# A change to a kernel

A Trainium2 kernel in raw Bass for eight cores. Each change is traced through the code before it is run; then its result is given, and at the end why.

## The inputs

The reference program's inputs, by name, type and shape, before any split over the cores:

~~~text
L0_attn_x: float32 [4, 4096, 1024]
L0_attn_A_ssm: float32 [1024, 16]
L0_attn_B_ssm: float32 [1024, 16]
L0_attn_C_ssm: float32 [1024, 16]
L0_attn_D_ssm: float32 [1024]
L0_attn_scale1: float32 [1024]
L0_attn_scale2: float32 [1024]
L0_attn_w1: float32 [1024, 4096]
L0_attn_b1: float32 [4096]
L0_attn_w2: float32 [4096, 1024]
L0_attn_b2: float32 [1024]
L0_ffn_g_shared: float32 [1024]
L0_ffn_W1_s: float32 [2, 1024, 4096]
L0_ffn_b1_s: float32 [2, 4096]
L0_ffn_W2_s: float32 [2, 4096, 1024]
L0_ffn_b2_s: float32 [2, 1024]
L0_ffn_g_routed: float32 [1024]
L0_ffn_W1_r: float32 [8, 1024, 4096]
L0_ffn_b1_r: float32 [8, 4096]
L0_ffn_W2_r: float32 [8, 4096, 1024]
L0_ffn_b2_r: float32 [8, 1024]
L0_ffn_centroids: float32 [1024, 8]
~~~

## The kernel

This version passes the check below. Parts that the changes do not touch are left out, as marked.

~~~python
import contextlib
import numpy as np
import ml_dtypes
import concourse.bass as bass
import concourse.mybir as mybir
from concourse.bass_utils import run_bass_kernel_spmd
F32 = mybir.dt.float32
BF16 = mybir.dt.bfloat16
AF = mybir.ActivationFunctionType
ALU = mybir.AluOpType
AX = mybir.AxisListType
D = 1024
G = 8
NS = 16
HID = 4096
NH = HID // 128
NER, NES = 8, 2
EPS_LN = 1e-5
EPS_RMS = 1e-6
EPS_FFN = 1.1920929e-7
TT = 512
# ... lines 22 to 24 left out
NI = len(SLOTS)
T0 = [sum(SLOTS[:i]) for i in range(NI + 1)]
NPT = T0[NI]
BT = 512
NSLOT = 8
# ... lines 30 to 32 left out
CB = 64
NG4 = 32
def build_program(NT=4):
    TC = NT * TT
    NC = TC // CL
    NTG = TC // 128
    nc = bass.Bass("TRN2", target_bir_lowering=False)
    dr = {}
    def din(name, shape, dt=F32):
        dr[name] = nc.dram_tensor(name, list(shape), dt, kind="ExternalInput")
# ... lines 43 to 81 left out
    xs_d = nc.dram_tensor("xs_d", [NPT * 128, D], BF16, kind="Internal")
# ... lines 83 to 88 left out
    with es:
        def sbt(name, shape, dt=F32):
            return es.enter_context(nc.sbuf_tensor(name, list(shape), dt))
        def sem(name):
            return es.enter_context(nc.semaphore(name))
        XB = sbt("XB", (128, 2 * G * TC))
        BIG = XB[:, 0:G * TC]
        XR = XB[:, G * TC:2 * G * TC]
        MXS = sbt("MXS", (128, 8192))
        SCR = sbt("SCR", (128, 9536))
        COEF = sbt("COEF", (128, 320))
        IDXH = sbt("IDXH", (128, NI * 8))
        BIA = sbt("BIA", (128, (1 + NES) * NH))
        B1T = sbt("B1T", (128, 2 * NH))
        B2ROW = sbt("B2ROW", (128, D))
        CENT = sbt("CENT", (128, G * NER))
        IOT = sbt("IOT", (128, 96))
        IDE = sbt("IDE", (128, 128))
        IDB = sbt("IDB", (128, 128), BF16)
# ... lines 108 to 110 left out
        ps = [es.enter_context(nc.psum_tensor(f"ps{i}", [128, TT], F32))
# ... lines 112 to 115 left out
        st_z = [sem(f"st_z{i}") for i in range(4)]
        ld_zx = sem("ld_zx")
        ld_b2a = sem("ld_b2a")
        ld_ring = [sem(f"ld_ring{i}") for i in range(NSLOT)]
        ld_b2s = sem("ld_b2s")
        zero_xs = sem("zero_xs")
# ... lines 122 to 129 left out
        dve_done = sem("dve_done")
        AT = {}
# ... lines 132 to 135 left out
        act_norm = sem("act_norm")
# ... lines 137 to 140 left out
        act_x = sem("act_x")
        act_st4 = sem("act_st4")
        act_acc = sem("act_acc")
        act_sig = sem("act_sig")
        act_u = sem("act_u")
# ... lines 146 to 149 left out
        pe_v = sem("pe_v")
        pe_y = sem("pe_y")
        pe_zs = sem("pe_zs")
# ... lines 153 to 159 stand in the diff
        pe_u2 = sem("pe_u2")
        pe_tr = sem("pe_tr")
        pe_r1 = sem("pe_r1")
# ... lines 163 to 188 left out
        ABc = B2ROW[:, 256:512]
        RR = B2ROW[:, 512:640]
        INV = B2ROW[:, 640:768]
        MS = B2ROW[:, 768:896]
# ... lines 193 to 199 stand in the diff
                "p (c g) -> p c g", g=32)
        def Te(g):
            o = (g % 16) * 128
            return SCR[:, o:o + 128]
# ... lines 204 to 224 left out
        xn_bf = MXS[:, :].bitcast(BF16)
        xn_v = xn_bf.rearrange("p (dg t) -> p dg t", t=TC)
        def cv8(i):
            return COEF[:, 280 + i * G:280 + (i + 1) * G]
        MVB = 8192 + 1208
        R8 = [SCR[:, 8192 + 128 * i:8192 + 128 * (i + 1)] for i in range(7)]
        LG, SG, M1, M2, EX, TQ, CU = R8
        MB = SCR[:, 9088:9152].bitcast(BF16)
        MV = SCR[:, 9152:9184]
        ST6 = SCR[:, 9184:9208]
# ... lines 235 to 239 left out
        CS8 = SCR[:, 9464:9472]
# ... lines 241 to 256 left out
        def over_e(col, e=8):
            return col.unsqueeze(2).broadcast_to(
                [col.shape[0], col.shape[1], e])
# ... lines 260 to 270 left out
        uh_all = XR[:, 0:8192].bitcast(BF16)
        uh_all = XR[:, 0:8192].bitcast(BF16)
        hR = XR[:, 0:8192].bitcast(BF16)
        hF = XR[:, 0:4096].bitcast(BF16)
# ... lines 275 to 281 stand in the diff
        ygat = [[XR[:, (2 * a + b) * 1024:(2 * a + b + 1) * 1024]
                 for b in range(2)] for a in range(4)]
        MEAN = MV.rearrange("p (g c) -> p g c", c=2)[:, :, 0]
        VAR = MV.rearrange("p (g c) -> p g c", c=2)[:, :, 1]
        def uh(tg):
            return uh_all[:, tg * 1024:(tg + 1) * 1024]
        def acc(tg, dmh=None):
            if dmh is None:
                return BIG[:, tg * 1024:(tg + 1) * 1024]
            return BIG[:, tg * 1024 + dmh * 512:tg * 1024 + (dmh + 1) * 512]
        def ystage(s_):
            return XR[:, 8192 + s_ * 512:8192 + (s_ + 1) * 512]
        def ring(j):
            o = (j % NSLOT) * 1024
            return SCR[:, o:o + 1024].bitcast(BF16)
        def chunk(u, kind):
            return u * 4 + kind + (0 if u < NUA else NI * 32)
# ... lines 299 to 304 stand in the diff
        NCONST = 11
        DC_N = 40
        @block.vector
        def _(vector):
            n = [0]
            def done(ins, *key):
                ins.then_inc(dve_done, 1)
                n[0] += 1
                if key:
                    AT[key] = n[0]
            def own():
                vector.wait_ge(dve_done, n[0])
            def tt_(out, a, c, op, *key):
                own()
                done(vector.tensor_tensor(out, a, c, op), *key)
            def ts_(out, a, s1, s2, op0, op1, *key):
                own()
                done(vector.tensor_scalar(out, a, s1, s2, op0, op1), *key)
            def stt_(out, a, s, c, op0, op1, *key):
                own()
                done(vector.scalar_tensor_tensor(out, a, s, c, op0, op1),
                     *key)
# ... lines 327 to 357 left out
            for sb in range(4):
                c0 = sb * CB
                mu, va, ve, rs, qv, nt = [
                    t[:, c0:c0 + CB] for t in (MU, VAR_, VE_, RS_, QV_, NT2)]
                aa, ab = AAc[:, c0:c0 + CB], ABc[:, c0:c0 + CB]
                b0 = 2 * (sb % 2)
# ... lines 364 to 385 left out
                if sb >= 2:
                    own()
                    done(vector.reciprocal(
                        RR[:, (sb - 2) * CB:(sb - 1) * CB], qv))
                own()
                for c in range(c0, c0 + DC_N):
# ... lines 392 to 397 stand in the diff
                o = 4096 + (k % 2) * 512
                done(vector.tensor_tensor(
                    SCR[:, o:o + 512].rearrange("p (g q n) -> p g q n",
                                                q=G, n=NS),
# ... lines 402 to 438 left out
            for blk in range(17):
# ... lines 440 to 445 left out
                if blk > 0:
                    tb = blk - 1
                    vector.wait_ge(pe_mt, tb + 1)
                    done(vector.tensor_tensor(
                        xn_v[:, :, tb * 128:(tb + 1) * 128].rearrange(
                            "p q (c i) -> p q c i", i=CL),
                        ps_bf(4 + tb % 4).rearrange(
# ... lines 453 to 532 stand in the diff
            tt_(LG, LG, TQ, ALU.subtract)
            tt_(g3(LG), g3(LG), over_e(RS), ALU.mult, "lg")
# ... lines 535 to 574 left out
            done(vector.tensor_copy(
                BS8, CU.rearrange("p (e g) -> p e g", e=8)[:, :, NTG - 1]))
# ... lines 577 to 585 stand in the diff
            done(vector.reduce_sum(
                NB8, TQ.rearrange("p (e k) -> p e k", e=8), AX.X))
            for i in sorted(range(NI), key=lambda i: -SLOTS[i]):
# ... lines 589 to 595 left out
                tt_(TQ[:, 0:8], TQ[:, 0:8], TIE, ALU.add)
                own()
                done(vector.max(TQ[:, 8:16], TQ[:, 0:8]))
# ... lines 599 to 604 stand in the diff
            done(vector.memset(RST, 1.0))
            own()
# ... lines 607 to 619 left out
            stt_(IDX.rearrange("p (b c) -> p b c", c=NCH), over_e(EID, NCH),
                 float(NCH * 128), over_g(CI, NI), ALU.mult, ALU.add)
            stt_(IDH.rearrange("p (b c) -> p b c", c=8), over_e(EID, 8),
                 float(8 * 128), over_g(CI[:, 0:8], NI), ALU.mult, ALU.add)
# ... lines 624 to 629 stand in the diff
                own()
                done(vector.reduce_sum(PF, g3(TQ), AX.X))
                tt_(gs_(PA), over_e(PF, NI), over_g(LO15, NTG), ALU.subtract)
# ... lines 633 to 636 left out
                tt_(gs_(PA), gs_(PA), over_g(BASE, NTG), ALU.add)
                tt_(PA, PA, PB, ALU.mult)
                own()
# ... lines 640 to 652 stand in the diff
                    vector.wait_ge(pe_tr, T0[i] + tt + 1)
                    bank = (4 if i == 0 else 4 - 4 * ((i - 1) % 2)) + tt
# ... lines 655 to 660 left out
            for i in range(NI):
# ... lines 662 to 665 left out
                for dmh in range(2):
                    vector.wait_ge(pe_r2, i * 16 + dmh * 8 + 8)
# ... lines 668 to 690 left out
        def _(scalar):
            scalar.wait_ge(dve_done, AT[("const",)])
            scalar.wait_ge(ld_ssm, NSSM * 16)
            scalar.activation(Vc, Ac, AF.Exp).then_inc(act_set, 1)
            scalar.activation(Wc, Ac, AF.Exp, scale=-1.0
                              ).then_inc(act_set, 1)
            scalar.activation(T1, At, AF.Exp).then_inc(act_set, 1)
# ... lines 698 to 700 left out
            scalar.activation(Tc, Ac, AF.Exp).then_inc(act_set, 1)
            scalar.wait_ge(dve_done, AT[("lat",)])
            scalar.wait_ge(act_set, 4)
            scalar.activation(At, T1, AF.Exp).then_inc(act_set, 1)
            scalar.activation(dA16, T1, AF.Exp, scale=float(CL)
                              ).then_inc(act_set, 1)
            scalar.activation(Vc, Ac, AF.Exp, scale=J15).then_inc(act_set, 1)
            scalar.wait_ge(dve_done, AT[("ema",)])
            for i in range(CL):
                scalar.activation(Wc[:, i * 128:(i + 1) * 128], T1, AF.Exp,
                                  scale=float(i + 1)).then_inc(act_set, 1)
# ... lines 712 to 716 left out
            for sb in range(4):
# ... lines 718 to 726 left out
                ve, rs, qv = [t[:, c0:c0 + CB] for t in (VE_, RS_, QV_)]
                scalar.wait_ge(dve_done, AT[("ve0", sb)])
                scalar.activation(rs, ve, AF.Ln).then_inc(act_st, 1)
# ... lines 730 to 739 left out
                for c in range(c0 + DC_N, c0 + CB):
                    scalar.activation(
                        XBc[:, c, :], XBc[:, c, :], AF.Identity,
                        bias=ABc[:, c:c + 1], scale=AAc[:, c:c + 1]
                        ).then_inc(act_norm, 1)
# ... lines 745 to 779 left out
            scalar.activation(INV, MS, AF.Ln, scale=1.0 / D, bias=EPS_RMS
                              ).then_inc(act_inv, 1)
            scalar.wait_ge(act_inv, 1)
# ... lines 783 to 841 stand in the diff
                base = 4 * (i % 2)
                scalar.wait_ge(ld_b1[i % 2], 16 * (i // 2 + 1))
                for hsub in range(NH):
                    scalar.wait_ge(pe_r1, i * NH + hsub + 1)
                    scalar.activation(
                        hR[:, hsub * BT:hsub * BT + 128 * SLOTS[i]],
                        ps[base + hsub % 4][:, 0:128 * SLOTS[i]], AF.Gelu,
                        bias=B1T[:, (i % 2) * NH + hsub:
                                 (i % 2) * NH + hsub + 1]
                        ).then_inc(act_r, 1)
            for s_ in range(4):
                scalar.wait_ge(st_y[s_], 16 * ((2 * NPT + 3 - s_) // 4))
# ... lines 854 to 856 left out
        def _(tensor):
            tensor.wait_ge(ld_ssm, NSSM * 16)
            tensor.wait_ge(dve_done, AT[("kv",)])
            for i in range(CL):
                ins = tensor.matmul(
                    ps[4 + i // 4][:, (i % 4) * 128:(i % 4 + 1) * 128],
                    SHIFT[:, i * 128:(i + 1) * 128], KV, start=True, stop=True)
                if i % 4 == 3:
                    ins.then_inc(pe_tc, 1)
            for sb in range(4):
                c0 = sb * CB
                b0 = 2 * (sb % 2)
# ... lines 869 to 871 left out
                for m in range(16):
                    ins = tensor.matmul(
# ... lines 874 to 876 left out
                ins.then_inc(pe_sum, 1)
                for s_ in range(4):
                    tensor.wait_ge(act_sq, 4 * sb + s_ + 1)
                    for m in range(4):
                        ins = tensor.matmul(
# ... lines 882 to 885 left out
                    ins.then_inc(pe_sq, 1)
            def to_states(k):
                tensor.wait_ge(dve_done, AT[("ve", k)])
                if k >= 2:
                    tensor.wait_ge(dve_done, AT[("scan", k - 2)])
                for gi in range(4):
                    g = 4 * k + gi
                    ins = tensor.matmul(
# ... lines 894 to 896 left out
                ins.then_inc(pe_v, 1)
# ... lines 898 to 901 left out
            tensor.wait_ge(dve_done, AT[("norm", 3)])
            tensor.wait_ge(act_norm, 4 * (CB - DC_N))
            tensor.wait_ge(act_tc, 4)
            to_states(0)
            for k in range(NG4):
# ... lines 907 to 912 left out
                for gi in range(4):
# ... lines 914 to 917 left out
                    ins = tensor.matmul(y, We(g), Sb(g)[:, 127:255],
                                        start=False, stop=True)
                ins.then_inc(pe_y, 1)
                if k >= 2:
                    sum_squares(k - 2)
            sum_squares(NG4 - 2)
# ... lines 924 to 930 stand in the diff
                    tensor.wait_ge(dve_done, AT[("mT", blk - 4)])
                for c in range(8):
                    ins = tensor.transpose(
                        ps_bf(4 + blk % 4)[:, c * 128:(c + 1) * 128],
# ... lines 935 to 1041 stand in the diff
                for tt in range(SLOTS[i]):
                    for dg in range(G):
                        ins = tensor.transpose(
# ... lines 1045 to 1047 left out
                    ins.then_inc(pe_tr, 1)
            tensor.wait_ge(dve_done, AT[("u2", NUA * 32 - 1)])
            tensor.wait_ge(act_u, NUA * 16)
            transposes(0, 4)
            for i in range(NI):
# ... lines 1053 to 1058 left out
                for hc in range(NCH):
                    j = j0 + hc
                    tensor.wait_ge(ld_ring[j % NSLOT], 16 * (j // NSLOT + 1))
                    w1c = ring(j)
                    for hs in range(2):
                        hsub = hc * 2 + hs
                        if hsub >= 4:
                            tensor.wait_ge(act_r, i * NH + hsub - 3)
                        last = None
                        for dg in range(G):
                            last = tensor.matmul(
# ... lines 1070 to 1075 left out
                        last.then_inc(pe_r1, 1)
# ... lines 1077 to 1084 left out
                for dmh in range(2):
                    bank = other if dmh == 0 else base
                    if dmh == 1:
                        tensor.wait_ge(act_r, (i + 1) * NH)
                    for h4 in range(8):
                        j = j0 + NCH + dmh * 8 + h4
                        tensor.wait_ge(ld_ring[j % NSLOT],
                                       16 * (j // NSLOT + 1))
                        w2c = ring(j)
                        last = None
                        for hq in range(4):
                            hsub = h4 * 4 + hq
                            if dmh == 0:
                                tensor.wait_ge(act_r, i * NH + hsub + 1)
                            for tt in range(SLOTS[i]):
                                last = tensor.matmul(
# ... lines 1101 to 1105 left out
                        last.then_inc(pe_r2, 1)
            tensor.wait_ge(dve_done, AT[("y", NI - 1, 1)])
            tensor.wait_ge(act_r, NI * NH)
# ... lines 1109 to 1111 left out
        def _(gpsimd):
# ... lines 1113 to 1137 left out
            def freed(j):
                jr = j - NUA * 4
                if jr < 0 or jr >= NI * 32:
# ... lines 1141 to 1147 stand in the diff
                    i, kind = jr // 32, jr % 32
                    if kind < NCH:
                        gpsimd.wait_ge(pe_r1, i * NH + (kind + 1) * 2)
                    else:
                        gpsimd.wait_ge(pe_r2, i * 16 + kind - NCH + 1)
            def put_rows():
                gpsimd.wait_ge(dve_done, AT[("idx",)])
                gpsimd.wait_ge(zero_xs, 16 * NPT)
# ... lines 1156 to 1163 left out
            def load_unit(u):
                e, c = u // 8, u % 8
                for kind in range(4):
# ... lines 1167 to 1175 left out
                    gpsimd.dma_start(out=ring(j),
                                     in_=src[ch * 128:(ch + 1) * 128, :]
                                     ).then_inc(ld_ring[j % NSLOT], 16)
                    if u >= 2:
# ... lines 1180 to 1186 stand in the diff
            for i in range(NI):
                j0 = NUA * 4 + i * 32
                if i >= 2:
                    gpsimd.wait_ge(act_r, (i - 1) * NH)
# ... lines 1191 to 1196 left out
                for hc in range(NCH):
                    j = j0 + hc
                    freed(j - NSLOT)
                    gpsimd.indirect_dma_start(
# ... lines 1201 to 1207 left out
                        ).then_inc(ld_ring[j % NSLOT], 16)
                if i == 0:
                    gpsimd.wait_ge(dve_done, AT[("acc0", NTG - 1)])
# ... lines 1211 to 1217 left out
                for kk in range(NCH):
                    j = j0 + NCH + kk
                    freed(j - NSLOT)
                    gpsimd.indirect_dma_start(
# ... lines 1222 to 1224 left out
                        ).then_inc(ld_ring[j % NSLOT], 16)
            for u in range(NUA, NU):
                load_unit(u)
            for s_ in range(4):
                gpsimd.wait_ge(st_y[s_], 16 * ((2 * NPT + 3 - s_) // 4))
# ... lines 1230 to 1240 left out
        def _(sync):
            def put_y(i):
                for dmh in range(2):
                    for tt in range(SLOTS[i]):
                        k = 2 * T0[i] + dmh * SLOTS[i] + tt
                        r0 = (T0[i] + tt) * 128
                        sync.wait_ge(dve_done, AT[("y", i, dmh)]
# ... lines 1248 to 1266 left out
            for sb in range(4):
                src = dr["xp" if sb < 2 else "x"]
                lo = (sb % 2) * CB
                for q in range(G):
                    sync.dma_start(
                        out=chunks(sb // 2, q, lo, lo + CB),
                        in_=rows(src, q, lo, lo + CB)).then_inc(ld_x[sb], 16)
            for dst, src in [
# ... lines 1275 to 1280 left out
                    (cv8(1), dr["s2_r"][:, :]),
                    (cv8(3), dr["gs_r"][:, :]),
                    (cv8(4), dr["gr_r"][:, :]),
# ... lines 1284 to 1289 stand in the diff
                    sync.dma_start(
# ... lines 1291 to 1304 stand in the diff
                            "p (t d) -> p t d", d=D),
# ... lines 1306 to 1320 stand in the diff
                           ).then_inc(ld_b2s, 16)
            sync.wait_ge(put_xs, 2 * NTG * 16)
# ... lines 1323 to 1335 left out
            for tg in range(NTG):
                sync.wait_ge(dve_done, AT[("u2", NU * 32 - 16 + tg)])
                sync.dma_start(
                    out=out_h[tg * 128:(tg + 1) * 128, :],
                    in_=acc(tg)).then_inc(st_out, 16)
            sync.wait_ge(st_out, 16 * NTG)
# ... lines 1342 to 1420 left out
    TC = 2048
    NT = TC // TT
    x = np.asarray(inputs["L0_attn_x"], np.float32)
    shared = _prep_shared(inputs)
    zeros = np.zeros((TC, D), np.float32)
# ... lines 1426 to 1436 left out
~~~

## The check

Each version is built for the chip and then run in the instruction-level simulator with its race detector on. The run must end, and the outputs must be finite and agree with the reference within bounds. A version can fail by a data race, a semaphore race, a deadlock, NaN or inf, wrong values, a read of memory that it has not written, or a refusal by the build. The simulator fills memory that was never written with NaN and refuses most reads of bytes that still belong to an earlier tile.

## Change 1, to the kernel above

~~~diff
--- before.py
+++ after.py
@@ -153,7 +153,6 @@
         pe_mt = sem("pe_mt")
         pe_xt = sem("pe_xt")
         pe_lg = sem("pe_lg")
-        pe_cs = sem("pe_cs")
         pe_ut = sem("pe_ut")
         pe_rk = sem("pe_rk")
         pe_u1 = sem("pe_u1")
@@ -193,7 +192,8 @@
         XBc = XB[:, :].rearrange("p (c g) -> p c g", g=128)
         XRc = XR.rearrange("p (c g) -> p c g", g=128)
         mbf = BIG[:, 0:8192].bitcast(BF16)
-        ZER = SCR[:, 8192:9216]
+        B2A = SCR[:, 8192:9216]
+        ZER = B2ROW[:, 0:512]
         def sqx(i):
             o = 6144 + (i % 2) * 1024
             return MXS[:, o:o + 1024].bitcast(BF16).rearrange(
@@ -275,7 +275,7 @@
         hS = XR[:, 8192:12288].bitcast(BF16)
         xs_sb = XR[:, 12288:14336].bitcast(BF16)
         B2T = XR[:, 12288:13312]
-        XT = [XR[:, 8192:9216], XR[:, 9216:10240]]
+        XT = [XR[:, 13312:14336], XR[:, 14336:15360]]
         ZX = XR[:, 4096:12288]
         xgT = [XR[:, 14336:16384].bitcast(BF16),
                XR[:, 10240:12288].bitcast(BF16)]
@@ -299,6 +299,11 @@
         def ps_bf(i):
             return ps[i][:, :].bitcast(BF16)
         NF = 8
+        def order2(u):
+            parts = ([range(4), range(4, NTG)] if u == NF - 1
+                     else [range(NTG)])
+            return [(dmh, tg) for ts in parts for dmh in range(2)
+                    for tg in ts]
         NU = NF + NES * 8
         NUA = NU - 2
         NSSM = 13
@@ -392,6 +397,9 @@
                     done(vector.tensor_scalar(
                         XBc[:, c, :], XBc[:, c, :], AAc[:, c:c + 1],
                         ABc[:, c:c + 1], ALU.mult, ALU.add), "norm", sb)
+            vector.wait_ge(act_norm, 4 * (CB - DC_N))
+            own()
+            done(vector.memset(ZER, 0.0), "zeros")
             def expand_v(k):
                 if k >= 2:
                     vector.wait_ge(pe_v, k - 1)
@@ -453,80 +461,108 @@
                             "p (c q i) -> p q c i", q=G, i=CL),
                         cv8(1).unsqueeze(2).unsqueeze(3).broadcast_to(
                             [128, G, 8, CL]), ALU.mult), "mT", tb)
-            done(vector.memset(ZER, 0.0), "zeros")
             def unit(u):
-                if 2 <= u < 6:
-                    vector.wait_ge(ld_zx, 32 * (u - 1))
+                if 4 <= u < 8:
+                    vector.wait_ge(ld_zx, 32 * (u - 3))
                     own()
                     for zx in range(2):
                         for t in range(4):
-                            tg = (u - 2) * 4 + t
+                            tg = (u - 4) * 4 + t
                             o = zx * 4096 + t * 1024
                             done(vector.tensor_tensor(
                                 acc(tg), acc(tg), ZX[:, o:o + 1024],
                                 ALU.add), "zx", u)
                         own()
-                for dmh in range(2):
-                    for tg in range(NTG):
-                        k = u * 32 + dmh * 16 + tg
-                        vector.wait_ge(pe_u2, k + 1)
-                        if u == 0:
-                            done(vector.tensor_tensor(
-                                acc(tg, dmh), ps[4 + k % 4][:, :],
-                                B2ROW[:, dmh * 512:(dmh + 1) * 512],
-                                ALU.add), "u2", k)
-                            continue
-                        vector.wait_ge(dve_done, n[0] - 8)
+                for s_, (dmh, tg) in enumerate(order2(u)):
+                    k = u * 32 + s_
+                    vector.wait_ge(pe_u2, k + 1)
+                    if u == 0:
                         done(vector.tensor_tensor(
-                            acc(tg, dmh), acc(tg, dmh), ps[4 + k % 4][:, :],
+                            acc(tg, dmh), ps[4 + k % 4][:, :],
+                            B2A[:, dmh * 512:(dmh + 1) * 512],
                             ALU.add), "u2", k)
-            vector.wait_ge(ld_b2a, 16)
-            for u in range(NF):
-                unit(u)
-            vector.wait_ge(zero_xs, 16 * NPT)
-            own()
-            done(vector.memset(EX, 1.0), "ones32")
-            own()
-            for tg in range(NTG):
+                        continue
+                    vector.wait_ge(dve_done, n[0] - 8)
+                    done(vector.tensor_tensor(
+                        acc(tg, dmh), acc(tg, dmh), ps[4 + k % 4][:, :],
+                        ALU.add), "u2", k)
+                    if u == NF - 1 and s_ in (11, 14, 17, 20):
+                        stats(s_ // 3 - 3)
+                    if u == NF - 1 and s_ == 22:
+                        scales_a(0)
+                    if u == NF - 1 and s_ == 28:
+                        scales_b(0)
+            def stats(tg):
                 own()
                 for hh in range(2):
-                    done(vector.bn_stats(ST6[:, hh * 6:hh * 6 + 6],
-                                         acc(tg, hh)), "bn", tg)
-                own()
-                done(vector.bn_aggr(MV[:, tg * 2:tg * 2 + 2],
-                                    ST6[:, 0:12]))
-                vector.wait_ge(pe_lg, tg + 1)
-                done(vector.tensor_copy(LG[:, tg * 8:tg * 8 + 8],
-                                        ps[4 + tg % 2][:, 0:8]), "lgraw", tg)
-            vector.wait_ge(pe_cs, 1)
-            done(vector.tensor_copy(CS8, ps[6][:, 0:8]), "cs")
-            ts_(VE, VAR, EPS_LN, None, ALU.add, ALU.bypass, "ve")
-            own()
-            done(vector.reciprocal(QV, VE))
-            tt_(QV, QV, VAR, ALU.mult, "qv")
-            vector.wait_ge(act_st4, 4)
-            tt_(NT_, RS, RS, ALU.mult)
-            tt_(NT_, NT_, VE, ALU.mult)
-            ts_(NT_, NT_, -0.5, 1.5, ALU.mult, ALU.add)
-            tt_(RS, RS, NT_, ALU.mult)
-            tt_(AA, RS, I4, ALU.mult)
-            stt_(AB, MEAN, -1.0, AA, ALU.mult, ALU.mult)
-            ts_(S1, RS, 1.0, None, ALU.add, ALU.bypass)
-            stt_(SB, MEAN, -1.0, RS, ALU.mult, ALU.mult, "coef4")
-            own()
-            for tg in range(NTG + 1):
-                if tg < NTG:
+                    done(vector.bn_stats(
+                        ST6[:, hh * 6:hh * 6 + 6], acc(tg, hh)))
+                own()
+                done(vector.bn_aggr(MV[:, tg * 2:tg * 2 + 2], ST6[:, 0:12]))
+            def scales_a(grp):
+                c = slice(4 * grp, 4 * grp + 4)
+                ts_(VE[:, c], VAR[:, c], EPS_LN, None, ALU.add, ALU.bypass,
+                    "ve", grp)
+                own()
+                done(vector.reciprocal(QV[:, c], VE[:, c]))
+                tt_(QV[:, c], QV[:, c], VAR[:, c], ALU.mult, "qv", grp)
+            def scales_b(grp):
+                c = slice(4 * grp, 4 * grp + 4)
+                vector.wait_ge(act_st4, 4 * grp + 4)
+                tt_(NT_[:, c], RS[:, c], RS[:, c], ALU.mult)
+                tt_(NT_[:, c], NT_[:, c], VE[:, c], ALU.mult)
+                ts_(NT_[:, c], NT_[:, c], -0.5, 1.5, ALU.mult, ALU.add)
+                tt_(RS[:, c], RS[:, c], NT_[:, c], ALU.mult)
+                tt_(AA[:, c], RS[:, c], I4[:, c], ALU.mult)
+                stt_(AB[:, c], MEAN[:, c], -1.0, AA[:, c], ALU.mult,
+                     ALU.mult)
+                ts_(S1[:, c], RS[:, c], 1.0, None, ALU.add, ALU.bypass)
+                stt_(SB[:, c], MEAN[:, c], -1.0, RS[:, c], ALU.mult,
+                     ALU.mult)
+                own()
+            def normal(grp):
+                for tg in range(4 * grp, 4 * grp + 4):
                     done(vector.tensor_scalar(
                         uh(tg), acc(tg), AA[:, tg:tg + 1], AB[:, tg:tg + 1],
                         ALU.mult, ALU.add), "uh", tg)
-                if tg > 0:
-                    tp = tg - 1
-                    vector.wait_ge(pe_ut, tp + 1)
-                    done(vector.tensor_tensor(
-                        xn_v[:, :, tp * 128:(tp + 1) * 128],
-                        ps_bf(6 + tp % 2).rearrange("p (dg t) -> p dg t",
-                                                    t=128),
-                        over_e(cv8(3), 128), ALU.mult), "xnT", tp)
+            def features(tg):
+                vector.wait_ge(pe_ut, tg + 1)
+                done(vector.tensor_tensor(
+                    xn_v[:, :, tg * 128:(tg + 1) * 128],
+                    ps_bf(6).rearrange("p (dg t) -> p dg t", t=128),
+                    over_e(cv8(3), 128), ALU.mult), "xnT", tg)
+            vector.wait_ge(ld_b2a, 16)
+            for u in range(NF - 1):
+                unit(u)
+            own()
+            done(vector.memset(EX, 1.0), "ones32")
+            own()
+            unit(NF - 1)
+            own()
+            normal(0)
+            for grp in range(4):
+                t0, more = 4 * grp, grp < 3
+                if more:
+                    stats(t0 + 4)
+                    stats(t0 + 5)
+                features(t0)
+                if more:
+                    stats(t0 + 6)
+                    stats(t0 + 7)
+                features(t0 + 1)
+                if more:
+                    scales_a(grp + 1)
+                features(t0 + 2)
+                features(t0 + 3)
+                if more:
+                    scales_b(grp + 1)
+                    normal(grp + 1)
+            vector.wait_ge(pe_lg, NTG)
+            done(vector.tensor_copy(LG, ps[7][:, 0:128]))
+            done(vector.tensor_copy(CS8, ps[7][:, 128:136]), "lgraw")
+            vector.wait_ge(act_acc, NTG)
+            own()
+            unit(NF)
             vector.wait_ge(ld_b2s, 32)
             tt_(B2ROW[:, :], B2ROW[:, :], B2T, ALU.add, "b2sum")
             tt_(g3(TQ), over_e(MEAN), over_g(CS8, NTG), ALU.mult)
@@ -577,9 +613,7 @@
             tt_(CU, CU, EX, ALU.subtract)
             tt_(g3(EX), CU.rearrange("p (e g) -> p g e", e=8),
                 g3(ps[4][:, 0:128]), ALU.add, "rank")
-            vector.wait_ge(act_acc, NTG)
-            own()
-            unit(NF)
+            unit(NF + 1)
             tt_(TQ.rearrange("p (e k) -> p e k", e=8), over_e(BS8, 16),
                 over_g(K128, 8), ALU.is_gt)
             own()
@@ -599,6 +633,7 @@
                 ts_(oh, TQ[:, 0:8], TQ[:, 8:9], None, ALU.is_equal,
                     ALU.bypass)
                 stt_(NB8, oh, -float(size), NB8, ALU.mult, ALU.add)
+            own()
             es_ = lambda ap: ap.rearrange("p (e s) -> p e s", e=8)
             ohe = OH.rearrange("p (s e) -> p e s", e=8)
             own()
@@ -624,6 +659,7 @@
             ts_(BIX, EID, 128.0, CI[:, 0:1], ALU.mult, ALU.add)
             own()
             done(vector.tensor_copy(EIX, EID))
+            unit(NF + 2)
             gs_ = lambda ap: ap.rearrange("p (g s) -> p g s", s=NI)
             for mm_, pf_, pu in ((M1, P1F, P1U), (M2, P2F, P2U)):
                 tt_(TQ, EX, mm_, ALU.mult)
@@ -640,13 +676,13 @@
                 done(vector.reduce_sum(PF, gs_(PA), AX.X))
                 own()
                 done(vector.tensor_copy(pu, PF), "idx")
-            unit(NF + 1)
+            unit(NF + 3)
             own()
             for tg in range(NTG):
                 done(vector.tensor_tensor(acc(tg), acc(tg), B2ROW[:, :],
                                           ALU.add), "acc0", tg)
             own()
-            for u in range(NF + 2, NUA):
+            for u in range(NF + 4, NUA):
                 unit(u)
             def xg_evac(i):
                 for tt in range(SLOTS[i]):
@@ -783,59 +819,79 @@
             scalar.activation(INV, INV, AF.Exp, scale=-0.5
                               ).then_inc(act_inv, 1)
             scalar.wait_ge(act_inv, 2)
-            for blk in range(16):
+            def scale_y(blk):
                 for c in range(8 * blk + 2, 8 * blk + 8):
                     scalar.activation(
                         mbf[:, c * 128:(c + 1) * 128], XRc[:, c, :],
                         AF.Copy, scale=INV[:, c:c + 1]).then_inc(act_mb, 1)
+            def gelu(u, hsub, tq, l):
+                hid = hF if u < NF else hS
+                col = u * 4 + hsub
+                scalar.wait_ge(pe_u1, u * 16 + l + 1)
+                scalar.activation(
+                    hid[:, hsub * TC + tq * TT:hsub * TC + (tq + 1) * TT],
+                    ps[l % 4][:, :], AF.Gelu,
+                    bias=BIA[:, col:col + 1]).then_inc(act_u, 1)
+            def quarter(u, tq):
+                for hsub in range(4):
+                    gelu(u, hsub, tq, tq * 4 + hsub)
             def unit(u):
-                hid = hF if u < NF else hS
-                e, c = u // 8, u % 8
                 for hsub in range(4):
                     for tq in range(NT):
-                        l = hsub * NT + tq
-                        scalar.wait_ge(pe_u1, u * 16 + l + 1)
-                        if u == 0 and hsub == 0 and tq == 0:
-                            scalar.wait_ge(st_z[0], 128)
-                        col = e * NH + c * 4 + hsub
-                        scalar.activation(
-                            hid[:, hsub * TC + tq * TT:
-                                hsub * TC + (tq + 1) * TT],
-                            ps[l % 4][:, :], AF.Gelu,
-                            bias=BIA[:, col:col + 1]).then_inc(act_u, 1)
+                        gelu(u, hsub, tq, hsub * NT + tq)
             scalar.wait_ge(ld_const, NCONST * 16)
-            for u in range(NF):
+            for blk in range(8):
+                scale_y(blk)
+            scalar.wait_ge(st_z[0], 128)
+            quarter(0, 0)
+            for tq in (1, 2):
+                for blk in range(4 * tq + 4, 4 * tq + 8):
+                    scale_y(blk)
+                quarter(0, tq)
+            quarter(0, 3)
+            for u in range(1, NF):
                 unit(u)
-            for tg in range(NTG):
-                b0 = (tg % 2) * 2
-                scalar.wait_ge(pe_xt, tg + 1)
+            def scales(grp):
+                c = slice(4 * grp, 4 * grp + 4)
+                scalar.wait_ge(dve_done, AT[("ve", grp)])
+                scalar.activation(RS[:, c], VE[:, c], AF.Ln
+                                  ).then_inc(act_st4, 1)
+                scalar.wait_ge(act_st4, 4 * grp + 1)
+                scalar.activation(RS[:, c], RS[:, c], AF.Exp, scale=-0.5
+                                  ).then_inc(act_st4, 1)
+                scalar.wait_ge(dve_done, AT[("qv", grp)])
+                scalar.activation(I4[:, c], QV[:, c], AF.Ln, bias=EPS_FFN
+                                  ).then_inc(act_st4, 1)
+                scalar.wait_ge(act_st4, 4 * grp + 3)
+                scalar.activation(I4[:, c], I4[:, c], AF.Exp, scale=-0.5
+                                  ).then_inc(act_st4, 1)
+            def raw_features(tg):
                 if tg >= 2:
                     scalar.wait_ge(pe_lg, tg - 1)
                 for hh in range(2):
+                    scalar.wait_ge(pe_xt, 2 * tg + hh + 1)
                     scalar.activation(XT[tg % 2][:, hh * 512:hh * 512 + 512],
-                                      ps[b0 + hh][:, :],
+                                      ps[4 + hh][:, :],
                                       AF.Copy).then_inc(act_x, 1)
-            scalar.wait_ge(dve_done, AT[("ve",)])
-            scalar.activation(RS, VE, AF.Ln).then_inc(act_st4, 1)
-            scalar.wait_ge(act_st4, 1)
-            scalar.activation(RS, RS, AF.Exp, scale=-0.5
-                              ).then_inc(act_st4, 1)
-            scalar.wait_ge(dve_done, AT[("qv",)])
-            scalar.activation(I4, QV, AF.Ln, bias=EPS_FFN
-                              ).then_inc(act_st4, 1)
-            scalar.wait_ge(act_st4, 3)
-            scalar.activation(I4, I4, AF.Exp, scale=-0.5
-                              ).then_inc(act_st4, 1)
-            for tg in range(NTG):
-                scalar.wait_ge(dve_done, AT[("uh", tg)])
-                scalar.activation(acc(tg), acc(tg), AF.Identity,
-                                  bias=SB[:, tg:tg + 1],
-                                  scale=S1[:, tg:tg + 1]
-                                  ).then_inc(act_acc, 1)
+            scales(0)
+            for grp in range(4):
+                for t in range(4):
+                    raw_features(4 * grp + t)
+                    if t == 2 and grp < 3:
+                        scales(grp + 1)
+                for tg in range(4 * grp, 4 * grp + 4):
+                    scalar.wait_ge(dve_done, AT[("uh", tg)])
+                    scalar.activation(acc(tg), acc(tg), AF.Identity,
+                                      bias=SB[:, tg:tg + 1],
+                                      scale=S1[:, tg:tg + 1]
+                                      ).then_inc(act_acc, 1)
+                if grp > 0:
+                    quarter(NF, grp - 1)
+            quarter(NF, 3)
             scalar.wait_ge(dve_done, AT[("lg",)])
             scalar.activation(SG, LG, AF.Exp, scale=-1.0
                               ).then_inc(act_sig, 1)
-            for u in range(NF, NUA):
+            for u in range(NF + 1, NUA):
                 unit(u)
             scalar.wait_ge(put_xs, 2 * NTG * 16)
             for i in range(NI):
@@ -924,7 +980,7 @@
             sum_squares(NG4 - 1)
             tensor.wait_ge(ld_const, NCONST * 16)
             tensor.wait_ge(dve_done, AT[("ms",)])
-            for blk in range(16):
+            def y_features(blk):
                 tensor.wait_ge(dve_done, AT[("mb", blk)])
                 tensor.wait_ge(act_mb, 6 * (blk + 1))
                 if blk >= 4:
@@ -935,107 +991,117 @@
                         mbf[:, (8 * blk + c) * 128:(8 * blk + c + 1) * 128],
                         IDB[:, :])
                 ins.then_inc(pe_mt, 1)
+            def hidden(u, hsub, tq, l):
+                j, hs = chunk(u, hsub // 2), hsub % 2
+                tensor.wait_ge(ld_ring[j % NSLOT], 16 * (j // NSLOT + 1))
+                w1c = ring(j)
+                if u * 16 + l >= 4:
+                    tensor.wait_ge(act_u, u * 16 + l - 3)
+                last = None
+                for dg in range(G):
+                    last = tensor.matmul(
+                        ps[l % 4][:, :],
+                        w1c[:, dg * 256 + hs * 128:
+                            dg * 256 + (hs + 1) * 128],
+                        xn_bf[:, dg * TC + tq * TT:dg * TC + (tq + 1) * TT],
+                        start=(dg == 0), stop=(dg == G - 1))
+                last.then_inc(pe_u1, 1)
+            def quarter(u, tq):
+                for hsub in range(4):
+                    hidden(u, hsub, tq, tq * 4 + hsub)
+            def sums2(u):
+                hid = hF if u < NF else hS
+                for s_, (dmh, tg) in enumerate(order2(u)):
+                    k = u * 32 + s_
+                    j = chunk(u, 2 + dmh)
+                    w2c = ring(j)
+                    if tg % 4 == 0:
+                        tensor.wait_ge(ld_ring[j % NSLOT],
+                                       16 * (j // NSLOT + 1))
+                        tq = tg // 4
+                        tensor.wait_ge(act_u, u * 16 + (
+                            4 * tq + 4 if u in (0, NF) else 13 + tq))
+                    if k >= 4:
+                        tensor.wait_ge(dve_done, AT[("u2", k - 4)])
+                    last = None
+                    for hsub in range(4):
+                        last = tensor.matmul(
+                            ps[4 + k % 4][:, :],
+                            hid[:, hsub * TC + tg * 128:
+                                hsub * TC + (tg + 1) * 128],
+                            w2c[:, hsub * 512:(hsub + 1) * 512],
+                            start=(hsub == 0), stop=(hsub == 3))
+                    last.then_inc(pe_u2, 1)
             def unit(u):
-                hid = hF if u < NF else hS
-                for kind in range(2):
-                    j = chunk(u, kind)
-                    tensor.wait_ge(ld_ring[j % NSLOT], 16 * (j // NSLOT + 1))
-                    w1c = ring(j)
-                    for hs in range(2):
-                        for tq in range(NT):
-                            l = (kind * 2 + hs) * NT + tq
-                            k = u * 16 + l
-                            if k >= 4:
-                                tensor.wait_ge(act_u, k - 3)
-                            if kind == 0 and hs == 0 and u == 0:
-                                tensor.wait_ge(dve_done,
-                                               AT[("mT", tq * 4 + 3)])
-                            if kind == 0 and hs == 0 and u == NF:
-                                tensor.wait_ge(dve_done,
-                                               AT[("xnT", tq * 4 + 3)])
-                            last = None
-                            for dg in range(G):
-                                last = tensor.matmul(
-                                    ps[l % 4][:, :],
-                                    w1c[:, dg * 256 + hs * 128:
-                                        dg * 256 + (hs + 1) * 128],
-                                    xn_bf[:, dg * TC + tq * TT:
-                                          dg * TC + (tq + 1) * TT],
-                                    start=(dg == 0), stop=(dg == G - 1))
-                            last.then_inc(pe_u1, 1)
-                if u == NF:
+                for hsub in range(4):
+                    for tq in range(NT):
+                        hidden(u, hsub, tq, hsub * NT + tq)
+                if u == NF + 1:
                     tensor.wait_ge(dve_done, AT[("mb",)])
                     tensor.matmul(ps[4][:, 0:128], TRI[:, :], MB,
                                   start=True, stop=True)
                     tensor.matmul(ps[5][:, 0:128], ONE[:, :], MB,
                                   start=True, stop=True).then_inc(pe_rk, 1)
                     tensor.wait_ge(dve_done, AT[("rank",)])
-                for dmh in range(2):
-                    j = chunk(u, 2 + dmh)
-                    tensor.wait_ge(ld_ring[j % NSLOT], 16 * (j // NSLOT + 1))
-                    w2c = ring(j)
-                    for tg in range(NTG):
-                        k = u * 32 + dmh * 16 + tg
-                        if dmh == 0 and tg % 4 == 0:
-                            tensor.wait_ge(act_u, u * 16 + 12 + tg // 4 + 1)
-                        if k >= 4:
-                            tensor.wait_ge(dve_done, AT[("u2", k - 4)])
-                        last = None
-                        for hsub in range(4):
-                            last = tensor.matmul(
-                                ps[4 + k % 4][:, :],
-                                hid[:, hsub * TC + tg * 128:
-                                    hsub * TC + (tg + 1) * 128],
-                                w2c[:, hsub * 512:(hsub + 1) * 512],
-                                start=(hsub == 0), stop=(hsub == 3))
-                        last.then_inc(pe_u2, 1)
-            for u in range(NF):
+                sums2(u)
+            for blk in range(8):
+                y_features(blk)
+            for tq in range(NT):
+                tensor.wait_ge(dve_done, AT[("mT", tq * 4 + 3)])
+                quarter(0, tq)
+                if tq < 2:
+                    for blk in range(4 * tq + 8, 4 * tq + 12):
+                        y_features(blk)
+            sums2(0)
+            for u in range(1, NF):
                 unit(u)
             tensor.wait_ge(dve_done, AT[("ones32",)])
-            tensor.wait_ge(act_u, NF * 16)
-            last = None
+            tensor.wait_ge(dve_done, AT[("u2", NF * 32 - 1)])
             for dg in range(G):
-                last = tensor.matmul(ps[6][:, 0:8], EX,
-                                     CENT[:, dg * 8:(dg + 1) * 8],
-                                     start=(dg == 0), stop=(dg == G - 1))
-            last.then_inc(pe_cs, 1)
+                tensor.matmul(ps[7][:, 128:136], EX,
+                              CENT[:, dg * 8:(dg + 1) * 8],
+                              start=(dg == 0), stop=(dg == G - 1))
             def logits(tg):
                 tensor.wait_ge(act_x, 2 * tg + 2)
-                if tg >= 2:
-                    tensor.wait_ge(dve_done, AT[("lgraw", tg - 2)])
                 last = None
                 for dg in range(G):
                     last = tensor.matmul(
-                        ps[4 + tg % 2][:, 0:8],
+                        ps[7][:, tg * 8:tg * 8 + 8],
                         XT[tg % 2][:, dg * 128:(dg + 1) * 128],
                         CENT[:, dg * 8:(dg + 1) * 8],
                         start=(dg == 0), stop=(dg == G - 1))
                 last.then_inc(pe_lg, 1)
             for tg in range(NTG):
-                b0 = (tg % 2) * 2
-                if tg >= 2:
-                    tensor.wait_ge(act_x, 2 * (tg - 1))
+                for hh in range(2):
+                    if tg >= 1:
+                        tensor.wait_ge(act_x, 2 * (tg - 1) + hh + 1)
+                    for dg in range(4 * hh, 4 * hh + 4):
+                        ins = tensor.transpose(
+                            ps[4 + hh][:, (dg % 4) * 128:
+                                       (dg % 4 + 1) * 128],
+                            acc(tg)[:, dg * 128:(dg + 1) * 128], IDE[:, :])
+                    ins.then_inc(pe_xt, 1)
+                tensor.wait_ge(dve_done, AT[("uh", tg)])
+                if tg >= 1:
+                    tensor.wait_ge(dve_done, AT[("xnT", tg - 1)])
                 for dg in range(G):
                     ins = tensor.transpose(
-                        ps[b0 + dg // 4][:, (dg % 4) * 128:
-                                         (dg % 4 + 1) * 128],
-                        acc(tg)[:, dg * 128:(dg + 1) * 128], IDE[:, :])
-                ins.then_inc(pe_xt, 1)
+                        ps_bf(6)[:, dg * 128:(dg + 1) * 128],
+                        uh(tg)[:, dg * 128:(dg + 1) * 128], IDB[:, :])
+                ins.then_inc(pe_ut, 1)
                 if tg > 0:
                     logits(tg - 1)
-            logits(NTG - 1)
-            for tg in range(NTG):
-                tensor.wait_ge(dve_done, AT[("uh", tg)])
-                if tg >= 2:
-                    tensor.wait_ge(dve_done, AT[("xnT", tg - 2)])
-                else:
-                    tensor.wait_ge(dve_done, AT[("cs",)])
-                for dg in range(G):
-                    ins = tensor.transpose(
-                        ps_bf(6 + tg % 2)[:, dg * 128:(dg + 1) * 128],
-                        uh(tg)[:, dg * 128:(dg + 1) * 128], IDB[:, :])
-                ins.then_inc(pe_ut, 1)
-            for u in range(NF, NUA):
+                if tg == NTG - 1:
+                    logits(tg)
+                if tg % 4 == 3 and tg > 3:
+                    tq = tg // 4 - 1
+                    tensor.wait_ge(dve_done, AT[("xnT", tq * 4 + 3)])
+                    quarter(NF, tq)
+            tensor.wait_ge(dve_done, AT[("xnT", NTG - 1)])
+            quarter(NF, 3)
+            tensor.wait_ge(dve_done, AT[("lgraw",)])
+            sums2(NF)
+            for u in range(NF + 1, NUA):
                 unit(u)
             def transposes(i, bank):
                 tensor.wait_ge(ld_xs, 16 * (i + 1))
@@ -1141,7 +1207,11 @@
                     u = (j if jr < 0 else j - NI * 32) // 4
                     kind = j % 4
                     if kind < 2:
-                        gpsimd.wait_ge(pe_u1, u * 16 + (kind + 1) * 8)
+                        gpsimd.wait_ge(pe_u1, u * 16 + (
+                            14 + 2 * kind if u in (0, NF)
+                            else (kind + 1) * 8))
+                    elif u == NF - 1:
+                        gpsimd.wait_ge(pe_u2, u * 32 + 20 + 12 * (kind - 2))
                     else:
                         gpsimd.wait_ge(pe_u2, u * 32 + (kind - 1) * 16)
                 else:
@@ -1180,7 +1250,7 @@
                         copies(2)
             for u in range(NUA):
                 load_unit(u)
-                if u == NF + 2:
+                if u == NF + 4:
                     put_rows()
             for k in range(3):
                 gpsimd.wait_ge(copy_w[k], 16 * ((192 + 2 - k) // 3))
@@ -1284,6 +1354,13 @@
                     (BIA[:, 0:NH], dr["b1a_r"][:, :]),
                     (BIA[:, NH:(1 + NES) * NH], dr["b1s_r"][:, :])]:
                 sync.dma_start(out=dst, in_=src).then_inc(ld_const, 16)
+            sync.wait_ge(dve_done, AT[("norm", 3)])
+            sync.dma_start(out=B2A, in_=dr["b2a0"][:, :]
+                           ).then_inc(ld_b2a, 16)
+            sync.wait_ge(dve_done, AT[("zeros",)])
+            for i in range(NPT):
+                sync.dma_start(out=xs_d[i * 128:(i + 1) * 128, :],
+                               in_=ZER.bitcast(BF16)).then_inc(zero_xs, 16)
             sync.wait_ge(dve_done, AT[("z", NG4 - 1)])
             for b in range(4):
                 for q in range(G):
@@ -1291,14 +1368,12 @@
                         out=rows(z_d, q, 32 * b, 32 * b + 32),
                         in_=chunks(1, q, 32 * b, 32 * b + 32)
                         ).then_inc(st_z[b], 16)
-            sync.wait_ge(dve_done, AT[("mT", 15)])
-            sync.dma_start(out=B2ROW[:, :], in_=dr["b2a0"][:, :]
-                           ).then_inc(ld_b2a, 16)
             for b in range(4):
                 sync.wait_ge(st_z[b], 128)
+            sync.wait_ge(dve_done, AT[("mT", 15)])
             for b in range(4):
                 if b > 0:
-                    sync.wait_ge(dve_done, AT[("zx", b + 1)])
+                    sync.wait_ge(dve_done, AT[("zx", b + 3)])
                 for t, src in ((0, z_d), (1, dr["x"])):
                     sync.dma_start(
                         out=ZX[:, t * 4096:(t + 1) * 4096].rearrange(
@@ -1306,15 +1381,8 @@
                         in_=src[b * 512:(b + 1) * 512, :].rearrange(
                             "(t p) d -> p t d", p=128)
                         ).then_inc(ld_zx, 16)
-                if b == 0:
-                    sync.wait_ge(dve_done, AT[("zeros",)])
-                    for i in range(NPT):
-                        sync.dma_start(
-                            out=xs_d[i * 128:(i + 1) * 128, :],
-                            in_=ZER[:, 0:512].bitcast(BF16)
-                            ).then_inc(zero_xs, 16)
-            sync.wait_ge(dve_done, AT[("u2", 31)])
-            sync.wait_ge(dve_done, AT[("zx", 5)])
+            sync.wait_ge(zero_xs, 16 * NPT)
+            sync.wait_ge(dve_done, AT[("zx", 7)])
             sync.dma_start(out=B2ROW[:, :], in_=dr["b2s0"][:, :]
                            ).then_inc(ld_b2s, 16)
             sync.dma_start(out=B2T, in_=dr["b2s1"][:, :]
~~~

### Trace

1. The hunks, in order.
- Semaphore `pe_cs` is dropped.
- `B2A = SCR[:, 8192:9216]` is new, and `ZER` becomes `B2ROW[:, 0:512]`.
- `XT` moves to XR 13312:15360.
- `order2(u)` is new: unit 7 is split into tiles 0-3, then 4-15.
- The `ZER` memset moves to just after the norm loop.
- DVE: `zx` moves to units 4-7; LayerNorm statistics are split into groups of 4 under keys `("ve", grp)` and `("qv", grp)`; logits are collected in ps[7]; unit NF runs earlier.
- An `own()` is added after the slot loop; `unit(NF + 2)` and `unit(NF + 3)` take new places.
- ACT: `scale_y`, `gelu`, `quarter`, `scales(grp)`, `raw_features`.
- PE: `y_features`, `hidden`, `quarter`, `sums2`; feature transposes use ps[4], ps[5] and ps[6], with logits in ps[7].
- gpsimd: counts in `freed`, and `put_rows` at u == NF + 4.
- sync: loads of B2A, zeros, ZX and B2ROW.

2. `pe_cs`. Its waiter and its increment are both removed. The centroid sums now go to ps[7] columns 128:136, and the later `logits` on the same engine increment `pe_lg`. DVE waits `pe_lg` 16 before copying `CS8`. By the Trainium skill's TensorE page, matmuls complete in program order, so the last logits increment covers the sums. This closes.

3. `ZER` over B2ROW 0:512. `ABc` occupies 256:512 and is read by ACT through `bias=ABc[:, c:c + 1]`. Does the memset overrun that read? Each of 4 blocks has 64 - 40 = 24 ACT norms, and `vector.wait_ge(act_norm, 4 * (CB - DC_N))` is 96, the total. `own()` covers the DVE side. RR, INV and MS start at 512 and are untouched. The zero DMAs wait `("zeros",)`, and the B2ROW reload waits `zero_xs` at 16 * NPT. Ordered.

4. `B2A` is filled after `("norm", 3)` and read in unit 0 after `ld_b2a` 16. It covers EX (8704:8832), MV (9152:9184) and ST6 (9184:9208). The EX memset follows unit 6 and an `own()`; the statistics start in unit 7. Both come after unit 0's last read of B2A. Earlier tenants of SCR 8192:9216 are among left-out lines, so nothing is claimed about them.

5. `order2(7)`: s_ 0-3 is dmh 0 of tiles 0-3, 4-7 is dmh 1, 8-19 is dmh 0 of tiles 4-15, and 20-31 is dmh 1. The triggers 11, 14, 17 and 20 give s_ // 3 - 3 = 0, 1, 2, 3, so statistics of tiles 0-3 follow step 7. The `zx` sums for those tiles were in unit 4. The accumulate distance also holds: unit 6 wrote (1, 0) as its step 16, more than 8 increments before unit 7 touches it. In `freed`, kind 2 at u = 7 waits for 20 sums (all of dmh 0), and kind 3 waits for 32. These agree.

6. ZX: unit u waits 32 * (u - 3), which is 32 at unit 4 and 128 at unit 7. Sync loads b = 1, 2, 3 after `("zx", 4)`, 5 and 6. Counts match.

7. XT at 13312:15360 starts where B2T (12288:13312) ends, and lies clear of hS (8192:12288) and uh (0:8192). No overlap with memory live in that phase.

8. acc in place: ACT overwrites acc(tg) after `("uh", tg)` and after its own `pe_xt` waits of 2 * tg + 2 for all four tiles of the group. PE's raw transposes and DVE's read are therefore done. PSUM ps[6] is guarded by `("xnT", tg - 1)`, and ps[4]/ps[5] by `act_x` 2 * (tg - 1) + hh + 1.

9. Keys of the new statistics. `scales_a` calls `ts_(VE[:, c], VAR[:, c], EPS_LN, None, ALU.add, ALU.bypass, "ve", grp)`, so `done` stores `AT[("ve", 0)]` to `AT[("ve", 3)]`. The removed line used `"ve"` alone, key `("ve",)`. Does anyone else use an indexed `("ve", k)`? Yes: PE's unchanged `to_states(k)` has `tensor.wait_ge(dve_done, AT[("ve", k)])`, for the state groups counted by k. In the earlier version the lookup needs such keys, and the printed statistics supplied only `("ve",)`; the indexed ones must come from DVE's state phase, whose recording line is left out (`expand_v(k)` fits). The first statistics use a different name, `("ve0", sb)`.

10. Which value does PE read? `AT` is a plain dict, and `done` assigns `AT[key] = n[0]`, so a later assignment replaces an earlier one. The vector body is emitted first: the scalar body already looks up `AT[("const",)]`, and the tensor body follows. By the time `to_states(0)` is emitted, all of DVE's program has been walked, and `AT[("ve", 0)]` holds the count of `scales_a(0)`, at step 22 of unit 7. Keys 1 to 3 hold the counts of `scales_a(1)` to `scales_a(3)` in the feature loop.

11. Running it. PE passes `("norm", 3)`, `act_norm` and `act_tc`, then `to_states(0)` waits for `dve_done` to reach a count issued inside unit 7. To get there DVE must pass `vector.wait_ge(pe_u2, k + 1)` from k = 0, and long before that `vector.wait_ge(pe_mt, tb + 1)`. Both are incremented by PE instructions placed after `to_states(0)` in the same stream. DVE's state phase also stops at `vector.wait_ge(pe_v, k - 1)` for k = 2, that is at 1, and `pe_v` is incremented only at the end of `to_states`. PE waits for DVE and DVE waits for PE, on every schedule.

12. Could another engine raise `dve_done`? The printed increments are all in the vector `done`, and a count that large needs the whole DVE stream. The key `("qv", grp)` may have a similar earlier user in left-out lines; the finding does not need it.

13. Weighing. Ranges, banks and counts in the rest of the diff close where their lines are printed. The reused key makes PE's first state wait point far into the future; the cycle is certain and comes early, before any new buffer is exercised. The forecast is that the run stops with PE at `to_states(0)` and DVE at `pe_v`: a deadlock.

Verdict before the run: it deadlocks (chance of passing: 3 in 100).

### Result

The version deadlocked.

~~~text
DeadlockException: Deadlock detected!
simulate(): machine quiescent with 5 timeline(s) still parked — deadlock:
  Core 0: PE waits for DVE, DVE waits for PE.
  Core 0: PE is stuck at I-6886 (EventSemaphore, just before kernel.py:949): dve_done (Sem139) is 245 and must be >= 809. DVE I-385 (TensorScalarPtr, kernel.py:432) would add 1, but comes 1 instruction after I-384, where DVE is stuck; 1568 more instructions would add to it.
  Core 0: DVE is stuck at I-384 (EventSemaphore, just before kernel.py:432): pe_v (Sem158) is 0 and must be >= 1. PE I-6890 (Matmult, kernel.py:949) would add 1, but comes 4 instructions after I-6886, where PE is stuck; 31 more instructions would add to it.
  Core 0: ACT is stuck at I-4386 (EventSemaphore, just before kernel.py:805): dve_done (Sem139) is 245 and must be >= 257. DVE I-385 (TensorScalarPtr, kernel.py:432) would add 1, but comes 1 instruction after I-384, where DVE is stuck; 1568 more instructions would add to it.
  Core 0: PL is stuck at I-24490 (EventSemaphore, just before kernel.py:1193): pe_y (Sem159) is 0 and must be >= 1. PE I-6905 (Matmult, kernel.py:974) would add 1, but comes 19 instructions after I-6886, where PE is stuck; 31 more instructions would add to it.
  Core 0: SP is stuck at I-26838 (EventSemaphore, just before kernel.py:1367): dve_done (Sem139) is 245 and must be >= 467. DVE I-385 (TensorScalarPtr, kernel.py:432) would add 1, but comes 1 instruction after I-384, where DVE is stuck; 1568 more instructions would add to it.
~~~

## Trying a fix

Steps 9 to 11 already found this fault: 809 is the later count under ("ve", 0), while dve_done is 245 with DVE parked for pe_v 1. Distinct names for both grouped statistics keys restore PE's state wait; ("qv", grp) likely risks the same clash.

~~~diff
--- before.py
+++ after.py
@@ -503,8 +503,8 @@
                 c = slice(4 * grp, 4 * grp + 4)
                 ts_(VE[:, c], VAR[:, c], EPS_LN, None, ALU.add, ALU.bypass,
-                    "ve", grp)
+                    "ln_ve", grp)
                 own()
                 done(vector.reciprocal(QV[:, c], VE[:, c]))
-                tt_(QV[:, c], QV[:, c], VAR[:, c], ALU.mult, "qv", grp)
+                tt_(QV[:, c], QV[:, c], VAR[:, c], ALU.mult, "ln_qv", grp)
             def scales_b(grp):
                 c = slice(4 * grp, 4 * grp + 4)
@@ -854,5 +854,5 @@
             def scales(grp):
                 c = slice(4 * grp, 4 * grp + 4)
-                scalar.wait_ge(dve_done, AT[("ve", grp)])
+                scalar.wait_ge(dve_done, AT[("ln_ve", grp)])
                 scalar.activation(RS[:, c], VE[:, c], AF.Ln
                                   ).then_inc(act_st4, 1)
@@ -860,5 +860,5 @@
                 scalar.activation(RS[:, c], RS[:, c], AF.Exp, scale=-0.5
                                   ).then_inc(act_st4, 1)
-                scalar.wait_ge(dve_done, AT[("qv", grp)])
+                scalar.wait_ge(dve_done, AT[("ln_qv", grp)])
                 scalar.activation(I4[:, c], QV[:, c], AF.Ln, bias=EPS_FFN
                                   ).then_inc(act_st4, 1)
~~~

The state phase keeps its own ("ve", k) counts, and both ends of each LayerNorm wait use the new names, so the early cycle is gone. No instruction or semaphore count changes. The remaining risk is a fault hidden behind the stop, chiefly an earlier user of SCR 8192:9216 in left-out lines when B2A is loaded after ("norm", 3). The printed group, bank and ring waits close, so a pass is more likely. Chance of passing: 80 in 100.

The patched version passed the check.

The run confirms that distinct names cure the deadlock; the patched version was not run on a chip. The grouped statistics keep their place and no overlap is given up. The `"ln_qv"` rename rests on a guess at left-out lines, and no run tested it alone, so its need is not proven. The forecast's "No instruction or semaphore count changes" holds for increments, not for the count that `to_states(0)` waits for.

## Why change 1 failed

`AT[key] = n[0]` keeps the last count recorded under a key, and PE looks it up after the whole vector body is emitted: the rule comes from the code. Before the change the key `("ve",)` could not collide with `("ve", k)`.

The waits are real semaphore waits and would also hang a chip, since the Trainium skill's hang page names an unsatisfiable set of waits as a cause (not run).

The trace in hindsight. The forecast was right, by the real cause. Steps 9 to 11 decided it. Step 9 inferred the earlier recording from left-out lines; the patched version bears it out, since `to_states` still finds its `("ve", k)` keys there although `scales_a` no longer records them.

Step 11 is false at the place where DVE stops: the message puts it at another `pe_v` wait, before a TensorScalarPtr at kernel.py:432 in the left-out lines, and not at the wait of `expand_v` for k = 2, which comes directly before a `tensor_tensor`. The cycle is the same.

Step 12 is false at "a count that large needs the whole DVE stream": 809 is needed, while the message implies 245 + 1 + 1568 = 1814 increments in all.

Step 13 is false at "before any new buffer is exercised". SP waits for 467, the `("z", NG4 - 1)` wait, which follows the B2A load and the zero-row DMAs from `ZER`.

Step 7 left `xs_sb` and `xgT`, which overlap XT, unchecked. Step 12's doubt about `"qv"` stays open: the message shows only that ACT was parked at 257, and the passing patch renamed both keys together. No second fault showed.

To carry over. When a change gives a recorded semaphore count a new key in a dict that later-emitted engines read, search every lookup of that name and index for an older user: the last write wins, and the older wait then points to the new count.
